# A change to a kernel

A Trainium2 kernel in raw Bass. Each change is traced through the code before it is run; then its result is given, and at the end why.

## The inputs

The reference program's inputs, by name, type and shape:

~~~text
x: float32 [6250, 128]
src: int32 [106250]
dst: int32 [106250]
edge_weight: float32 [106250]
L0_gnn_W1: float32 [257, 128]
L0_gnn_b1: float32 [128]
L0_gnn_W2: float32 [128, 128]
L0_gnn_b2: float32 [128]
L0_gnn_U1: float32 [256, 128]
L0_gnn_c1: float32 [128]
L0_gnn_U2: float32 [128, 128]
L0_gnn_c2: float32 [128]
L1_gnn_factors: float32 [6250, 128]
L1_gnn_Wm: float32 [256, 128]
L1_gnn_bm: float32 [128]
L1_gnn_Wc: float32 [256, 128]
L1_gnn_bc: float32 [128]
L2_gnn_W: float32 [4, 128, 32]
L2_gnn_a_l: float32 [4, 32]
L2_gnn_a_r: float32 [4, 32]
L3_gnn_W_in: float32 [2, 128, 128]
L3_gnn_W_out: float32 [2, 128, 128]
~~~

## The kernel

This version passes the check below. Parts that the changes do not touch are left out, as marked.

~~~python
from contextlib import ExitStack
import concourse.bass as bass
from concourse import mybir
P = 128
E = 106250
N = 6250
F = 128
HEADS = 4
HID = F // HEADS
EB = 512
CT = EB // P
NB = -(-E // EB)
NB += -NB % CT
EP = NB * EB
T = EP // P
TC = -(-T // P)
TL = T - (TC - 1) * P
NG = -(-N // EB)
NT = NG * CT
NP = NT * P
SLOTS = 4
STRETCH = 8
# ... lines 23 to 31 left out
def steps(eng, n, unroll, *pieces):
    last = max(lag for lag, _ in pieces)
    head = -(-(last + unroll) // unroll) * unroll
    main = max(head, n - n % unroll)
    def alone(i):
        for lag, f in pieces:
            if 0 <= i - lag < n:
                f((i - lag) // unroll, (i - lag) % unroll)
    for i in range(min(head, n + last)):
        alone(i)
    if main > head:
        with eng.Fori(head // unroll, main // unroll) as r:
            for u in range(unroll):
                for lag, f in pieces:
                    d = u - lag
                    f(r + d // unroll if d // unroll else r, d % unroll)
    for i in range(main, n + last):
        alone(i)
def gnn_program(nc, a, out):
# ... lines 51 to 55 left out
    def sem(name):
        return ctx.enter_context(nc.semaphore(name))
    def dram(name, shape, dt=F32):
        return nc.dram_tensor(name, shape, dt, kind="Internal").ap()
    with ctx:
        meta_d = dram("edge_meta", [4, EP], BF16)
        weight_d = dram("edge_weight_padded", [1, EP])
        dst_d = dram("dst_rows", [T, P])
        last_dst_d = dram("tile_last_dst", [1, T])
        start_d = dram("row_start", [1, NP + P])
        first_d = dram("receiver_rows", [EP, F])
        recv_d = dram("receiver_table", [NP, F])
        send_d = dram("sender_table", [NP, F])
        factor_d = dram("factor_table", [NP, F])
# ... lines 70 to 72 left out
        ident = sb("ident", [P, P])
# ... lines 74 to 86 left out
        wm = sb("wm", [P, 2, F]); bm = sb("bm", [P, 1]); wc = sb("wc", [P, 2, F]); bc = sb("bc", [P, 1])
# ... lines 88 to 90 left out
        gath_all = sb("gath", [P, 2 * STRETCH, CT, F + HEADS])
        gath = [gath_all[:, s, :, :] for s in range(2 * STRETCH)]
        recv = [sb(f"recv{s}", [P, CT, F]) for s in range(SLOTS)]
        meta = [sb(f"meta{s}", [P, 3, EB], BF16) for s in range(SLOTS)]
        rows = [sb(f"rows{s}", [P, CT, F + HEADS]) for s in range(SLOTS)]
        same = [sb(f"same{s}", [P, CT, P]) for s in range(2)]
        hid = [sb(f"hid{s}", [P, EB]) for s in range(2)]
# ... lines 98 to 114 left out
        bank = [ps(f"bank{k}") for k in range(8)]
        agg, aggT, y_nm, prod = recv[0:2], scan, recv[2:4], [sb(f"prod{s}", [P, EB]) for s in range(2)]
        xT_new, recv_o, firsts = den, same, gath
        v_done = sem("v_done")
        a_done = sem("a_done")
# ... lines 120 to 173 left out
        t_em = sem("t_em"); t_last = sem("t_last"); t_carry = sem("t_carry"); t_dlast = sem("t_dlast"); t_dcarry = sem("t_dcarry")
        t_sum = sem("t_sum"); t_weighted = sem("t_weighted")
        t_scoreT = sem("t_scoreT"); t_lastT = sem("t_lastT"); t_carryT = sem("t_carryT"); t_dlastT = sem("t_dlastT")
        t_dcarryT = sem("t_dcarryT")
        t_sumT = sem("t_sumT")
# ... lines 179 to 184 stand in the diff
            used = {"gath": 0, "x": 0}
            def carve(where, shape, dt=F32):
                n = shape[0] * (shape[1] if len(shape) > 1 else 1)
                words = n if dt != BF16 else n // 2
                flat = gath_all[:, :, :, :].rearrange("p s c f -> p (s c f)") if where == "gath" else x_nm[:, :, :].rearrange("p t f -> p (t f)")
                t = flat[:, used[where]:used[where] + words]
                used[where] += words
                t = t if dt == F32 else t.bitcast(dt)
                return t.rearrange("p (a b) -> p a b", b=shape[1]) if len(shape) > 1 else t
            dst_r, src_r = carve("x", [TC, P], I32), carve("x", [TC, P], I32)
            prev_r = psb("prev_r", [P, TC], I32)
            prev_f = psb("prev_f", [P, TC])
# ... lines 197 to 204 stand in the diff
            tiles = psb("tiles", [P, NT])
            tiles_i = psb("tiles_i", [P, NT], I32)
            inside = psb("inside", [P, NT])
            start_f = psb("start_f", [P, NT])
            end_f = psb("end_f", [P, NT])
            lone = psb("lone", [P, NT])
            start_t = psb("start_t", [NT, P])
            end_t = psb("end_t", [NT, P])
            found = xT[:, :].rearrange("p (t k) -> p t k", k=P)
            filled = sem("prep_filled"); zeroed = sem("prep_zeroed"); zero_ready = sem("prep_zero_ready")
            loaded = sem("prep_loaded"); ident_done = sem("ident_done")
            marked = sem("prep_marked"); written = sem("prep_written"); turned = sem("prep_turned")
            rows_f_ready = sem("prep_rows_f_ready"); p_done = sem("p_done"); turn_free = sem("prep_turn_free")
# ... lines 218 to 224 stand in the diff
            with nc.Block() as block:
                @block.sync
                def _(sp):
                    sp.wait_ge(filled, 3)
                    sp.sem_inc(filled, -3)
                    for r, t in ((dst_r, a["dst"]), (src_r, a["src"])):
                        sp.dma_start(r[:, 0:TC - 1, :], t[0:full * P].rearrange("(c p k) -> p c k", p=P, k=P)).then_inc(loaded, 16)
                        sp.dma_start(r[0:rest, TC - 1, :], t[full * P:(full + rest) * P].rearrange("(p k) -> p k", k=P)).then_inc(loaded, 16)
                        sp.dma_start(r[rest:rest + 1, TC - 1, 0:left], t[E - left:E].rearrange("(p k) -> p k", p=1)).then_inc(loaded, 16)
                    with nc.allow_non_contiguous_dma("one word of each tile"):
                        for c in range(TC):
                            lo, n = (1, P - 1) if c == 0 else (0, P if c < TC - 1 else rest + 1)
# ... lines 237 to 242 stand in the diff
                                   (w2[:, :], a["L0_gnn_W2"]), (b2[:, :], a["L0_gnn_b2"].partition_broadcast(P)),
# ... lines 244 to 250 stand in the diff
                                   (wh[:, :, :], a["L2_gnn_W"].rearrange("k f h -> f k h")),
                                   (al[:, :], a["L2_gnn_a_l"].rearrange("k h -> (k h)").partition_broadcast(P)),
                                   (ar[:, :], a["L2_gnn_a_r"].rearrange("k h -> (k h)").partition_broadcast(P)),
# ... lines 254 to 275 stand in the diff
                    sp.dma_start(start_d[0:1, NP:NP + P], tail[:, :]).then_inc(start_written, 16)
                    sp.wait_ge(start_written, 32)
                    sp.sem_inc(start_written, -32)
# ... lines 279 to 286 stand in the diff
                                    (t_er_free, 1), (t_cb_free, 1), (t_gath_free, 2 * STRETCH)):
                        sp.sem_inc(free, n)
                @block.scalar
# ... lines 290 to 300 stand in the diff
                    pool.memset(src_r[:, TC - 1, :], 0).then_inc(filled, 1)
                    pool.memset(prev_r[:, 1:TC], N).then_inc(p_done, 1)
                    pool.memset(prev_r[:, 0:1], -1).then_inc(p_done, 1)
                    pool.memset(ident[:, :], 0.0).then_inc(p_done, 1)
                    pool.memset(eps[:, :], LN_EPS).then_inc(p_done, 1)
                    pool.memset(over_head[:, :], 0.0).then_inc(p_done, 1)
                    pool.memset(tail[:, :], float(EP)).then_inc(p_done, 1)
                    pool.iota(node_i[:, :], pattern=[[P, NT]], base=0, channel_multiplier=1).then_inc(p_done, 1)
# ... lines 309 to 311 left out
                    pool.affine_select(out=ident[:, :], in_=ident[:, :], compare_op=ALU.not_equal, fill=1.0, base=0,
                                       pattern=[[-1, P]], channel_multiplier=1).then_inc(ident_done, 1)
                    pool.affine_select(out=over_head[:, :], in_=over_head[:, :], compare_op=ALU.not_equal, fill=1.0, base=0,
# ... lines 315 to 317 left out
                    for t in range(NT):
                        pool.indirect_dma_start(out=found[:, t, :], out_offset=None, in_=dst_d[:, :],
                                                in_offset=bass.IndirectOffsetOnAxis(ap=tiles_i[:, t:t + 1], axis=0),
                                                bounds_check=T - 1, oob_is_err=False).then_inc(found_in, 16)
                @block.vector
                def _(v):
                    def chain(ins):
# ... lines 325 to 337 stand in the diff
                    v.tensor_copy(first_dst[:, :], dst_r[:, :, 0]).then_inc(v_done, 1)
# ... lines 339 to 344 stand in the diff
                    v.sem_inc(v_done, -2)
                    chain(v.tensor_scalar(bar[:, :, :], goes[:, :, :], -1.0, BIG, ALU.add, ALU.mult))
                    chain(v.tensor_scalar(begins[:, :, :], goes[:, :, :], -1.0, 1.0, ALU.mult, ALU.add))
                    chain(v.memset(begins[:, :, 0:1], 0.0))
                    for c in range(TC):
                        v.tensor_tensor_scan(rank_f[:, c, :], begins[:, c, :], begins[:, c, :], 0.0, ALU.add, ALU.max).then_inc(v_done, 1)
                    v.wait_ge(v_done, TC)
                    v.sem_inc(v_done, -TC)
                    chain(v.tensor_copy(rank_b[:, :, :], rank_f[:, :, :]))
                    chain(v.tensor_scalar(begins[:, :, :], rank_f[:, :, :], 0.0, None, ALU.is_equal))
                    chain(v.tensor_tensor(begins[:, :, :], begins[:, :, :], goes[:, :, 0:1].to_broadcast([P, TC, P]), ALU.mult))
                    chain(v.tensor_scalar(first_b[:, :, :], begins[:, :, :], -1.0, BIG, ALU.add, ALU.mult))
# ... lines 357 to 359 left out
                    for c in range(TC):
                        n = P if c < TC - 1 else TL
                        v.wait_ge(turned, 1)
                        v.sem_inc(turned, -1)
                        v.tensor_copy(src_cols[:, c * P:c * P + n], bank[c % 2][:, 0:n])
                        v.tensor_copy(rank_cols[:, c * P:c * P + n], bank[c % 2][:, P:P + n]).then_inc(turn_free, 1)
                    v.wait_ge(ident_done, 2)
                    ones_at = over_head[:, :].rearrange("p (t h d) -> p t h d", h=HEADS, d=HID)[:, :, :, 0]
                    chain(v.reduce_sum(tile_of[:, :], ones_at, mybir.AxisListType.X))
                    chain(v.reduce_sum(head_of[:, :], ones_at.rearrange("p t h -> p h t"), mybir.AxisListType.X))
                    v.sem_inc(heads_ready, 1)
                    v.wait_ge(turned, 1)
# ... lines 372 to 391 stand in the diff
                    v.sem_inc(turned, -1)
                    chain(v.tensor_copy(start_t[:, :], bank[2][0:NT, 0:P]))
                    v.sem_inc(start_out, 1)
                    v.wait_ge(turned, 1)
                    v.sem_inc(turned, -1)
                    chain(v.tensor_copy(end_f[:, :], bank[3][:, 0:NT]))
# ... lines 398 to 402 left out
                    chain(v.tensor_scalar(end_f[:, :], end_f[:, :], -1.0, 0.0, ALU.add, ALU.max))
                    chain(v.tensor_copy(end_i[:, :], end_f[:, :]))
                    chain(v.tensor_scalar(lone[:, :], mask[:, :], -FAR, FAR, ALU.mult, ALU.add))
                    chain(v.tensor_tensor(lone[:, :], lone[:, :], start_f[:, :], ALU.add))
                    chain(v.tensor_copy(start_i[:, :], lone[:, :]))
                @block.tensor
                def _(pe):
# ... lines 410 to 412 left out
                    for c in range(TC):
                        if c >= 2:
                            pe.wait_ge(turn_free, 1)
                            pe.sem_inc(turn_free, -1)
                        pe.transpose(bank[c % 2][:, 0:P], src_f[:, c, :], ident[:, :])
                        pe.transpose(bank[c % 2][:, P:2 * P], rank_f[:, c, :], ident[:, :]).then_inc(turned, 1)
# ... lines 419 to 424 stand in the diff
                    pe.wait_ge(end_in, 16)
                    pe.sem_inc(end_in, -16)
                    pe.transpose(bank[3][:, 0:NT], end_t[:, :], ident[0:NT, 0:NT]).then_inc(turned, 1)
# ... lines 428 to 436 stand in the diff
            norm = k in (1, 2, 3, 5)
            turn = k in (0, 1, 2, 3, 6)
            makes_recv = k in (0, 1, 2)
            by_matmul = k in (0, 1, 2, 6)
            wx, wa = {1: (u1[:, 0, :], u1[:, 1, :]), 2: (wc[:, 0, :], wc[:, 1, :]), 4: (w_in[:, 0, :], w_in[:, 1, :]),
                      5: (w_out[:, 0, :], w_out[:, 1, :])}.get(k, (None, None))
            back = u2 if k == 1 else ident
            w_tab = {0: w1[:, 0, :], 2: wh[:, :, :].rearrange("p k h -> p (k h)"), 6: wm[:, 1, :]}.get(k)
            w_recv = {0: w1[:, 1, :], 1: wm[:, 0, :]}.get(k)
            width = F + HEADS if k == 3 else F
            from_d = att_scan_d if k == 3 else scan_d
            to_d = {0: send_d, 2: att_d, 3: send_d, 4: send_d, 6: factor_d}.get(k)
            to_w = F + HEADS if k == 2 else F
            agg_ps, hid_ps, rows_ps, x_ps, tab_ps = bank[0:2], bank[2:4], bank[4:6], bank[6], bank[7]
# ... lines 451 to 453 left out
            groups = [(NG + 1 - s) // 2 for s in range(2)]
            with nc.Block() as block:
                @block.gpsimd
                def _(pool):
                    def gather(q, s):
                        pool.wait_ge(n_gath_free, 1)
                        pool.sem_inc(n_gath_free, -1)
                        pool.tensor_copy(idx[s][:, :], end_i[:, part(q, s, 2, CT)]).then_inc(n_idx, 1)
                        pool.wait_ge(n_idx, 1)
                        pool.sem_inc(n_idx, -1)
                        for c in range(CT):
                            pool.indirect_dma_start(out=gath[s][:, c, 0:width], out_offset=None, in_=from_d[:, :],
                                                    in_offset=bass.IndirectOffsetOnAxis(ap=idx[s][:, c:c + 1], axis=0),
                                                    bounds_check=EP - 1, oob_is_err=False).then_inc(node_got[s], 16)
                    def scatter(q, s):
                        pool.wait_ge(n_recv_sc, 1)
                        pool.sem_inc(n_recv_sc, -1)
                        pool.tensor_copy(idx[2 + s][:, :], start_i[:, part(q, s, 2, CT)]).then_inc(n_idx, 1)
                        pool.wait_ge(n_idx, 1)
                        pool.sem_inc(n_idx, -1)
                        for c in range(CT):
                            pool.indirect_dma_start(out=first_d[:, :],
                                                    out_offset=bass.IndirectOffsetOnAxis(ap=idx[2 + s][:, c:c + 1], axis=0),
                                                    in_=recv_o[s][:, c, :], in_offset=None,
                                                    bounds_check=EP - 1, oob_is_err=False).then_inc(scattered[s], 16)
                    work = [(0, gather)] * gathers + [(7 if gathers else 0, scatter)] * makes_recv
                    if work:
                        steps(pool, NG, 2, *work)
                    if makes_recv:
                        pool.wait_ge(n_recv_all, 1)
                        pool.sem_inc(n_recv_all, -1)
                        for c in range(TC):
                            pool.indirect_dma_start(out=firsts[c % SLOTS][:, c // SLOTS, 0:F], out_offset=None, in_=recv_d[:, :],
                                                    in_offset=bass.IndirectOffsetOnAxis(ap=first_dst[:, c:c + 1], axis=0),
                                                    bounds_check=NP - 1, oob_is_err=False).then_inc(firsts_got, 16)
                @block.sync
                def _(sp):
                    if k in (0, 6):
                        sp.wait_ge(n_load_ready, 1)
                        sp.sem_inc(n_load_ready, -1)
                        x_in, whole = (a["x"] if k == 0 else a["L1_gnn_factors"]), N // P
                        sp.dma_start(x_nm[:, 0:whole, :], x_in[0:whole * P, :].rearrange("(t p) f -> p t f", p=P)).then_inc(n_load, 16)
                        sp.dma_start(x_nm[0:N - whole * P, whole, :], x_in[whole * P:N, :]).then_inc(n_load, 16)
# ... lines 497 to 502 left out
                    def store_receivers(q, s):
                        sp.wait_ge(n_recv, 1)
                        sp.sem_inc(n_recv, -1)
                        sp.dma_start(recv_d[part(q, s, 2, EB), :].rearrange("(t p) f -> p t f", p=P), recv_o[s][:, :, :]).then_inc(n_recv_stored[s], 16)
# ... lines 507 to 509 left out
                    if makes_recv:
                        sp.wait_ge(n_scat_all, 1)
                        sp.sem_inc(n_scat_all, -1)
                        sp.wait_ge(firsts_got, 16 * (firsts_before + TC))
# ... lines 514 to 517 left out
                        sp.wait_ge(n_first_out, 16 * TC)
                        sp.sem_inc(n_first_out, -16 * TC)
                    if k == 5:
                        sp.wait_ge(n_tab, NG)
                        sp.sem_inc(n_tab, -NG)
                        whole = N // P
                        sp.dma_start(out[0:whole * P, :].rearrange("(t p) f -> p t f", p=P), x_nm[:, 0:whole, :]).then_inc(out_done, 16)
                        sp.dma_start(out[whole * P:N, :], x_nm[0:N - whole * P, whole, :]).then_inc(out_done, 16)
                        sp.wait_ge(out_done, 32)
                @block.vector
                def _(v):
                    def chain(ins, n=1):
                        ins.then_inc(v_done, 1)
                        v.wait_ge(v_done, n)
                        v.sem_inc(v_done, -n)
# ... lines 533 to 539 left out
                    def aggregate(q, s):
# ... lines 541 to 549 left out
                        elif k == 3:
# ... lines 551 to 554 left out
                            for c in range(CT):
                                ins = v.tensor_tensor(o[:, c, :].rearrange("p (h d) -> p h d", h=HEADS), g[:, c, :].rearrange("p (h d) -> p h d", h=HEADS),
                                                      h[:, c, :].unsqueeze(2).to_broadcast([P, HEADS, HID]), ALU.mult)
                                ins.then_inc(v_done, 1)
# ... lines 559 to 662 left out
                def _(act):
                    def chain(ins):
                        ins.then_inc(a_done, 1)
                        act.wait_ge(a_done, 1)
                        act.sem_inc(a_done, -1)
                    def keep_aggT(q, s):
# ... lines 669 to 671 left out
                        act.activation(aggT[s][:, :], agg_ps[s][:, :], ACT.Copy).then_inc(n_aggT, 1)
# ... lines 673 to 712 left out
                def _(pe):
                    def turn_agg(q, s):
                        pe.wait_ge(n_agg, 1)
                        pe.sem_inc(n_agg, -1)
                        for c in range(CT):
                            ins = pe.transpose(agg_ps[s][:, c * P:(c + 1) * P], agg[s][:, c, :], ident[:, :])
                        ins.then_inc(n_agg_turned, 1)
                    def product(q, s):
                        pe.wait_ge(n_aggT, 1)
                        pe.sem_inc(n_aggT, -1)
                        pe.matmul(hid_ps[s][:, :], wa, aggT[s][:, :], start=True, stop=False)
                        pe.matmul(hid_ps[s][:, :], wx, xT[:, part(q, s, 2, EB)], start=False, stop=True).then_inc(n_hid_ps, 1)
                    def product_rows(q, s):
# ... lines 726 to 729 left out
                        for c in range(CT):
                            ins = pe.matmul(rows_ps[s][:, c * P:(c + 1) * P], hid[s][:, c * P:(c + 1) * P], back[:, :], start=True, stop=True)
                        ins.then_inc(n_rows_ps, 1)
                    def turn_x(q, s):
# ... lines 734 to 737 left out
                        for c in range(CT):
                            ins = pe.transpose(x_ps[:, c * P:(c + 1) * P], x_new[s][:, c, :], ident[:, :])
                        ins.then_inc(n_x_turned_a, 1)
                    def tables(q, s):
                        pe.wait_ge(n_xT_new, 1)
                        pe.sem_inc(n_xT_new, -1)
                        for w, b, ready in ((w_tab, 7, n_tab_ps), (w_recv, recv_bank, n_recv_ps)):
# ... lines 745 to 748 left out
                            for c in range(CT):
                                ins = pe.matmul(bank[b][:, c * P:(c + 1) * P], xT_new[s][:, c * P:(c + 1) * P], w, start=True, stop=True)
                            ins.then_inc(ready, 1)
# ... lines 752 to 759 left out
        def edge_phase(k):
# ... lines 761 to 766 left out
            with nc.Block() as block:
# ... lines 768 to 780 left out
                def _(sp):
                    def load(q, s):
                        sp.wait_ge(e_meta_free, 1)
                        sp.sem_inc(e_meta_free, -1)
                        lo, hi = marks
                        sp.dma_start(meta[s][:, lo:hi, :], meta_d[lo:hi, part(q, s, SLOTS, EB)].partition_broadcast(P)).then_inc(meta_in[s], 16)
                        if expands:
                            sp.wait_ge(e_recv_free, 1)
                            sp.sem_inc(e_recv_free, -1)
                            sp.dma_start(recv[s][:, :, :], first_d[part(q, s, SLOTS, EB), :].rearrange("(c p) f -> p c f", p=P)).then_inc(recv_in[s], 16)
                            if k == 1:
                                sp.dma_start(wrow[s][:, :], weight_d[:, part(q, s, SLOTS, EB)]).then_inc(recv_in[s], 16)
                    def store(q, s):
                        sp.wait_ge(e_rows, 1)
                        sp.sem_inc(e_rows, -1)
                        sp.dma_start(scan_d[part(q, s, SLOTS, EB), :].rearrange("(c p) f -> p c f", p=P), rows[s][:, :, 0:F]).then_inc(stored[s], 16)
                    steps(sp, NB, SLOTS, (0, load), (5, store))
                @block.tensor
                def _(pe):
                    def senders(q, s):
# ... lines 801 to 809 left out
                        if k >= 4:
                            for c in range(CT):
                                ins = pe.transpose(b[:, c * P:(c + 1) * P], g[:, c, 0:F], ident[:, :])
                            ins.then_inc(e_pre, 1)
# ... lines 814 to 816 left out
                        for c in range(CT):
                            o = b[:, c * P:(c + 1) * P]
                            pe.matmul(o, g[:, c, 0:F], ident[:, :], start=k != 1, stop=False)
                            ins = pe.matmul(o, recv[s][:, c, :], same[s % 2][:, c, :], start=False, stop=k != 1 or c == CT - 1)
                        ins.then_inc(e_pre, 1)
                    def message(q, s):
# ... lines 823 to 826 left out
                        pe.matmul(msg_ps[s % 2][:, :], w2[:, :], hid[s % 2][:, :], start=True, stop=True).then_inc(e_msg, 1)
                    def turn_back(q, s):
# ... lines 829 to 832 left out
                        for c in range(CT):
                            ins = pe.transpose(back_ps[s % 2][:, c * P:(c + 1) * P], scan[s % 2][:, c * P:(c + 1) * P], ident[:, :])
                        ins.then_inc(e_back, 1)
                    steps(pe, NB, SLOTS, (0, senders), *[(1, message)] * (k == 1), (3 if expands else 2, turn_back))
                @block.scalar
                def _(act):
                    def chain(ins):
                        ins.then_inc(a_done, 1)
                        act.wait_ge(a_done, 1)
                        act.sem_inc(a_done, -1)
                    def indices(q, s):
                        act.activation(idx[s][:, :], src_cols[:, part(q, s, SLOTS, CT)], ACT.Copy).then_inc(e_idx, 1)
# ... lines 845 to 855 left out
                    def keep_rows(q, s):
# ... lines 857 to 862 left out
                        ins = act.activation(rows[s][:, :, 0:F], back_ps[s % 2][:, :].rearrange("p (c f) -> p c f", f=F), ACT.Copy)
# ... lines 864 to 875 left out
                def _(v):
                    def chain(ins):
                        ins.then_inc(v_done, 1)
                        v.wait_ge(v_done, 1)
                        v.sem_inc(v_done, -1)
                    def same_receiver(q, s):
# ... lines 882 to 885 left out
                        v.tensor_tensor(same[s % 2][:, :, :], meta[s][:, 1, :].rearrange("p (c e) -> p c e", e=P),
                                        rank_cols[:, part(q, s, SLOTS, CT)].unsqueeze(2).to_broadcast([P, CT, P]), ALU.is_equal).then_inc(e_same, 1)
# ... lines 888 to 912 left out
        def attention_phase():
            U, SB = 2 * STRETCH, STRETCH
            fac_ps, wv_ps, back_ps, er_ps, cb = bank[0:2], bank[2:4], bank[4:6], bank[6], bank[7]
            R = SB * CT
            with nc.Block() as block:
# ... lines 918 to 930 left out
                def _(sp):
# ... lines 932 to 934 left out
                    with nc.allow_non_contiguous_dma("one word of each tile"):
                        sp.dma_start(last_bar[:, :], meta_d[3, :].rearrange("(t e) -> t e", e=P)[:, P - 1].partition_broadcast(HEADS)).then_inc(t_marks, 16)
                    def load(q, s):
                        sp.wait_ge(e_meta_free, 1)
                        sp.sem_inc(e_meta_free, -1)
                        sp.dma_start(meta[s % SLOTS][:, 1:2, :], meta_d[1:2, part(q, s, U, EB)].partition_broadcast(P)).then_inc(meta_in[s % SLOTS], 16)
                        sp.wait_ge(e_recv_free, 1)
                        sp.sem_inc(e_recv_free, -1)
                        sp.dma_start(recv[s % SLOTS][:, :, :], first_d[part(q, s, U, EB), :].rearrange("(c p) f -> p c f", p=P)).then_inc(recv_in[s % SLOTS], 16)
                    def store(q, s):
                        sp.wait_ge(e_rows, 1)
                        sp.sem_inc(e_rows, -1)
                        sp.dma_start(att_scan_d[part(q, s, U, EB), :].rearrange("(c p) f -> p c f", p=P), rows[s % SLOTS][:, :, :]).then_inc(stored[s % SLOTS], 16)
                    steps(sp, NB, U, (0, load), (13, store))
                @block.tensor
                def _(pe):
                    def receiver_scores(q, s):
# ... lines 952 to 957 left out
                        for c in range(CT):
                            ins = pe.matmul(er_ps[:, c * HEADS:(c + 1) * HEADS], same[s % 2][:, c, :], recv[s % SLOTS][:, c, 0:F:HID], start=True, stop=True)
                        ins.then_inc(t_er, 1)
                    def stretch(q, s):
# ... lines 962 to 968 left out
                        pe.transpose(cb[:, 0:P], em[b][:, :], ident[:, :]).then_inc(t_scoreT, 1)
# ... lines 970 to 986 left out
                        pe.transpose(cb[:, 0:P], sum_c[:, :], ident[:, :]).then_inc(t_sumT, 1)
                    def turn_weighted(q, s):
# ... lines 989 to 992 left out
                        for c in range(CT):
                            ins = pe.transpose(wv_ps[s % 2][:, c * P:(c + 1) * P], gath[s][:, c, 0:F], ident[:, :])
                        ins.then_inc(e_msg, 1)
                        pe.wait_ge(e_pre_free, 1)
                        pe.sem_inc(e_pre_free, -1)
                        for c in range(CT):
                            t = (s % SB) * CT + c
                            ins = pe.matmul(fac_ps[s % 2][:, c * P:(c + 1) * P], over_head[:, t * P:(t + 1) * P], factor_c[s // SB][:, :], start=True, stop=True)
                        ins.then_inc(e_pre, 1)
                    def turn_back(q, s):
# ... lines 1003 to 1006 left out
                        for c in range(CT):
                            ins = pe.transpose(back_ps[s % 2][:, c * P:(c + 1) * P], scan[s % 2][:, c * P:(c + 1) * P], ident[:, :])
                        ins.then_inc(e_back, 1)
                    steps(pe, NB, U, (0, receiver_scores), (1, stretch), (9, turn_weighted), (11, turn_back))
                @block.scalar
                def _(act):
                    def chain(ins):
                        ins.then_inc(a_done, 1)
                        act.wait_ge(a_done, 1)
                        act.sem_inc(a_done, -1)
                    def indices(q, s):
                        act.activation(idx[s][:, :], src_cols[:, part(q, s, U, CT)], ACT.Copy).then_inc(t_idx, 1)
                    def stretch(q, s):
# ... lines 1020 to 1024 left out
                        act.activation(weight_c[:, :], below_c[:, :], ACT.Exp, scale=-1.0).then_inc(a_done, 1)
                        act.activation(factor_c[b][:, :], drop_c[:, :], ACT.Exp, scale=-1.0).then_inc(a_done, 1)
                        act.wait_ge(a_done, 2)
                        act.sem_inc(a_done, -2)
# ... lines 1029 to 1043 left out
                    def keep_rows(q, s):
# ... lines 1045 to 1050 left out
                        act.activation(rows[s % SLOTS][:, :, 0:F], back_ps[s % 2][:, :].rearrange("p (c f) -> p c f", f=F), ACT.Copy).then_inc(a_done, 1)
                        lo = (s % SB) * CT * HEADS
                        act.activation(rows[s % SLOTS][:, :, F:F + HEADS], sum_em[s // SB][:, lo:lo + CT * HEADS].rearrange("p (c h) -> p c h", h=HEADS), ACT.Copy).then_inc(a_done, 1)
                        act.wait_ge(a_done, 2)
                        act.sem_inc(a_done, -2)
# ... lines 1056 to 1062 left out
                def _(v):
                    def chain(ins):
                        ins.then_inc(v_done, 1)
                        v.wait_ge(v_done, 1)
                        v.sem_inc(v_done, -1)
                    v.wait_ge(t_marks, 16 * (2 * HEADS + 1))
                    v.sem_inc(t_marks, -(16 * (2 * HEADS + 1)))
                    def same_receiver(q, s):
# ... lines 1071 to 1074 left out
                        v.tensor_tensor(same[s % 2][:, :, :], meta[s % SLOTS][:, 1, :].rearrange("p (c e) -> p c e", e=P),
                                        rank_cols[:, part(q, s, U, CT)].unsqueeze(2).to_broadcast([P, CT, P]), ALU.is_equal).then_inc(e_same, 1)
                    def scores(q, s):
# ... lines 1078 to 1082 left out
                        lo = (s % SB) * CT * HEADS
# ... lines 1084 to 1087 left out
                    def stretch(q, s):
# ... lines 1089 to 1102 left out
                        chain(v.tensor_tensor_scan(max_carry[:, 1:R + 1], last_bar[:, part(q, b, 2, R)], cb[0:HEADS, P:P + R], max_carry[:, 0:1], ALU.add, ALU.max))
# ... lines 1104 to 1111 left out
                        chain(v.scalar_tensor_tensor(max_c[:, 1:P + 1], first, max_c[:, 0:1], max_in[:, :], ALU.add, ALU.max))
                        v.scalar_tensor_tensor(below_c[:, :], max_c[:, 1:P + 1], -1e9, scoreT, ALU.max, ALU.subtract).then_inc(v_done, 1)
                        v.scalar_tensor_tensor(drop_c[:, :], max_c[:, 0:P], -1e9, bar, ALU.max, ALU.add).then_inc(v_done, 1)
# ... lines 1115 to 1120 left out
                        v.tensor_tensor_scan(sum_in[:, :], factor_c[b][:, :], weight_c[:, :], 0.0, ALU.mult, ALU.add).then_inc(v_done, 1)
                        v.tensor_tensor_scan(left_c[:, :], factor_c[b][:, :], zero_c[:, :], 1.0, ALU.mult, ALU.add).then_inc(v_done, 1)
# ... lines 1123 to 1135 left out
                        chain(v.tensor_tensor_scan(sum_carry[:, 1:R + 1], last_c[:, R:2 * R], last_c[:, 0:R], sum_carry[:, 0:1], ALU.mult, ALU.add))
# ... lines 1137 to 1144 left out
                        chain(v.scalar_tensor_tensor(sum_c[:, :], left_c[:, :], carried[:, 0:1], sum_in[:, :], ALU.mult, ALU.add))
                        v.sem_inc(t_sum, 1)
                    def weigh(q, s):
                        lo = (s % SB) * CT * HEADS
                        w = weight_em[s // SB][:, lo:lo + CT * HEADS].rearrange("p (c h) -> p c h", h=HEADS).unsqueeze(3).to_broadcast([P, CT, HEADS, HID])
                        wh_rows = gath[s][:, :, 0:F].rearrange("p c (h d) -> p c h d", h=HEADS)
                        v.tensor_tensor(wh_rows, wh_rows, w, ALU.mult).then_inc(t_weighted, 1)
                    def add_up(q, s):
# ... lines 1153 to 1155 left out
                        v.sem_inc(e_hid, -1)
                        v.wait_ge(e_scan_free, 1)
                        v.sem_inc(e_scan_free, -1)
                        chain(v.tensor_tensor_scan(scan[s % 2][:, :], fac_ps[s % 2][:, :], hid[s % 2][:, :], scan[1 - s % 2][:, EB - 1:EB], ALU.mult, ALU.add))
                        v.sem_inc(e_pre_free, 1)
# ... lines 1161 to 1167 stand in the diff
                attention_phase()
            else:
                edge_phase(k)
            node_phase(k)
_INS = ['x', 'src', 'dst', 'edge_weight', 'L0_gnn_W1', 'L0_gnn_b1', 'L0_gnn_W2', 'L0_gnn_b2', 'L0_gnn_U1', 'L0_gnn_c1',
        'L0_gnn_U2', 'L0_gnn_c2', 'L1_gnn_factors', 'L1_gnn_Wm', 'L1_gnn_bm', 'L1_gnn_Wc', 'L1_gnn_bc', 'L2_gnn_W',
        'L2_gnn_a_l', 'L2_gnn_a_r', 'L3_gnn_W_in', 'L3_gnn_W_out']
def kernel(**inputs):
# ... lines 1176 to 1185 left out
    out = nc.dram_tensor("out_0_dram", (N, F), F32, kind="ExternalOutput").ap()
# ... lines 1187 to 1189 left out
~~~

## The check

Each version is built for the chip and then run in the instruction-level simulator with its race detector on. The run must end, and the outputs must be finite and agree with the reference within bounds. A version can fail by a data race, a semaphore race, a deadlock, NaN or inf, wrong values, a read of memory that it has not written, or a refusal by the build. The simulator fills memory that was never written with NaN and refuses most reads of bytes that still belong to an earlier tile. The race detector takes semaphore waits and drains, with what follows from them, as order. Queue order serves between TensorE's matmuls and transposes, except in the row-tile case below; on another engine it does not order a compute instruction's write after an earlier compute instruction's read, whatever the distance. It also counts as data races, when nothing orders them, two engines on one PSUM bank and 32-partition quadrant, reads included; two matmuls from different row tiles of one tiling mode into one bank and quadrant; and two Pool instructions in which different Q7 cores both read or both write the same 16 partitions, the cores being counted from each operand's start partition. A wait on an engine's compute instruction covers its earlier compute instructions. Most reads of SBUF or PSUM bytes last written under another tensor's name are refused, padding included.

## Change 1, to the kernel above

~~~diff
--- before.py
+++ after.py
@@ -179,6 +179,9 @@
         t_below = sem("t_below"); t_exp_v = sem("t_exp_v")
         t_exp_p = sem("t_exp_p")
         e_idx_free = sem("e_idx_free")
+        def part(q, s, unroll, n):
+            lo = q * (unroll * n) + s * n
+            return slice(lo, lo + n) if isinstance(q, int) else bass.ds(lo, n)
         with ExitStack() as pctx:
             def psb(name, shape, dt=F32):
                 return pctx.enter_context(nc.sbuf_tensor(name, shape, dt))
@@ -197,8 +200,8 @@
             goes, bar, rank_b, first_b = (carve("x", [TC, P], BF16) for _ in range(4))
             begins = carve("x", [TC, P])
             dst_f, src_f, rank_f = carve("gath", [TC, P]), carve("gath", [TC, P]), carve("gath", [TC, P])
-            zeros = carve("gath", [EP * F // P // 32])
-            lasts, junk = carve("gath", [T]), carve("gath", [T])
+            zeros = carve("gath", [EP * F // P // (2 * NG)])
+            lasts, junk = carve("gath", [T]), (carve("gath", [T]), carve("x", [T]))
             node_i = psb("node_i", [P, NT], I32)
             node_f = psb("node_f", [P, NT])
             tail = psb("tail", [1, P])
@@ -218,7 +221,12 @@
             dst_written = sem("prep_dst_written"); lasts_in = sem("prep_lasts_in"); tiles_ready = sem("prep_tiles_ready")
             found_in = sem("prep_found_in"); start_ready = sem("prep_start_ready"); start_out = sem("prep_start_out")
             start_written = sem("prep_start_written"); end_in = sem("prep_end_in"); back_ready = sem("prep_back_ready")
-            weights_in = sem("weights_in"); heads_ready = sem("prep_heads_ready")
+            weights_in = sem("weights_in"); heads_ready = sem("prep_heads_ready"); dst_ready = sem("prep_dst_ready")
+            wm_in = sem("wm_in"); fac_in = [sem(f"fac_in{s}") for s in range(SLOTS)]
+            fac_last = same[0]; fac_last_ready = sem("fac_last_ready")
+            fac_turned = sem("fac_turned"); fac_tab = sem("fac_tab")
+            facT = sem("facT"); fac_bank_free = sem("fac_bank_free")
+            fac_stored = [sem(f"fac_stored{s}") for s in range(2)]
             full = (TC - 1) * P
             rest = E // P - full
             left = E % P
@@ -237,6 +245,7 @@
                             first = (c * P + lo - 1) * P
                             sp.dma_start(prev_r[lo:lo + n, c:c + 1],
                                          a["dst"][first:first + n * P].rearrange("(p k) -> p k", k=P)[:, P - 1:P]).then_inc(loaded, 16)
+                    sp.dma_start(wm[:, :, :], a["L1_gnn_Wm"].rearrange("(t p) n -> p t n", p=P)).then_inc(wm_in, 16)
                     for t, src in ((w1[:, 0, :], a["L0_gnn_W1"][0:F, :]), (w1[:, 1, :], a["L0_gnn_W1"][F:2 * F, :]),
                                    (w1w[:, :], a["L0_gnn_W1"][2 * F:2 * F + 1, :]),
                                    (b1[:, :], a["L0_gnn_b1"].rearrange("(p o) -> p o", o=1)),
@@ -244,7 +253,6 @@
                                    (u1[:, :, :], a["L0_gnn_U1"].rearrange("(t p) n -> p t n", p=P)),
                                    (c1[:, :], a["L0_gnn_c1"].rearrange("(p o) -> p o", o=1)),
                                    (u2[:, :], a["L0_gnn_U2"]), (c2[:, :], a["L0_gnn_c2"].partition_broadcast(P)),
-                                   (wm[:, :, :], a["L1_gnn_Wm"].rearrange("(t p) n -> p t n", p=P)),
                                    (bm[:, :], a["L1_gnn_bm"].rearrange("(p o) -> p o", o=1)),
                                    (wc[:, :, :], a["L1_gnn_Wc"].rearrange("(t p) n -> p t n", p=P)),
                                    (bc[:, :], a["L1_gnn_bc"].rearrange("(p o) -> p o", o=1)),
@@ -254,22 +262,26 @@
                                    (w_in[:, :, :], a["L3_gnn_W_in"].rearrange("t p n -> p t n")),
                                    (w_out[:, :, :], a["L3_gnn_W_out"].rearrange("t p n -> p t n"))):
                         sp.dma_start(t, src).then_inc(weights_in, 16)
+                    sp.wait_ge(dst_ready, 1)
+                    sp.sem_inc(dst_ready, -1)
+                    for c in range(TC):
+                        n = P if c < TC - 1 else TL
+                        sp.dma_start(dst_d[c * P:c * P + n, :], dst_f[0:n, c, :]).then_inc(dst_written, 16)
+                        with nc.allow_non_contiguous_dma("one word of each tile"):
+                            sp.dma_start(last_dst_d[0, c * P:c * P + n].rearrange("(p o) -> p o", o=1),
+                                         dst_f[0:n, c, P - 1:P]).then_inc(dst_written, 16)
+                    sp.wait_ge(dst_written, 32 * TC)
+                    sp.sem_inc(dst_written, -32 * TC)
+                    sp.dma_start(lasts[:, :], last_dst_d[0, :].partition_broadcast(P)).then_inc(lasts_in, 16)
                     sp.wait_ge(marked, 1)
                     sp.sem_inc(marked, -1)
                     for c in range(TC):
                         n = P if c < TC - 1 else TL
                         at = slice(c * P * P, (c * P + n) * P)
-                        sp.dma_start(dst_d[c * P:c * P + n, :], dst_f[0:n, c, :]).then_inc(dst_written, 16)
-                        with nc.allow_non_contiguous_dma("one word of each tile"):
-                            sp.dma_start(last_dst_d[0, c * P:c * P + n].rearrange("(p o) -> p o", o=1),
-                                         dst_f[0:n, c, P - 1:P]).then_inc(dst_written, 16)
                         for m, r in enumerate((goes, rank_b, bar, first_b)):
                             sp.dma_start(meta_d[m, at].rearrange("(p k) -> p k", k=P), r[0:n, c, :]).then_inc(written, 16)
                     sp.dma_start(weight_d[0:1, E:EP], zeros[0:1, 0:EP - E]).then_inc(written, 16)
                     sp.dma_start(weight_d[0, 0:E].rearrange("(p k) -> p k", k=1250), a["edge_weight"].rearrange("(p k) -> p k", k=1250)).then_inc(written, 16)
-                    sp.wait_ge(dst_written, 32 * TC)
-                    sp.sem_inc(dst_written, -32 * TC)
-                    sp.dma_start(lasts[:, :], last_dst_d[0, :].partition_broadcast(P)).then_inc(lasts_in, 16)
                     sp.wait_ge(start_out, 1)
                     sp.sem_inc(start_out, -1)
                     sp.dma_start(start_d[0, 0:NP].rearrange("(t p) -> t p", p=P), start_t[:, :]).then_inc(start_written, 16)
@@ -279,8 +291,8 @@
                     sp.dma_start(end_t[:, :], start_d[0, 1:NP + 1].rearrange("(t p) -> t p", p=P)).then_inc(end_in, 16)
                     sp.wait_ge(written, 16 * (4 * TC + 2))
                     sp.sem_inc(written, -(16 * (4 * TC + 2)))
-                    sp.wait_ge(weights_in, 16 * 19)
-                    sp.sem_inc(weights_in, -16 * 19)
+                    sp.wait_ge(weights_in, 16 * 18)
+                    sp.sem_inc(weights_in, -16 * 18)
                     for free, n in ((n_gath_free, 2), (n_agg_free, 2), (n_rows_free, 2), (n_x_bank_free, 1), (n_bank_free[7], 1), (n_bank_free[5], 1),
                                     (e_gath_free, SLOTS), (e_recv_free, SLOTS), (e_meta_free, SLOTS), (e_same_free, 2),
                                     (e_pre_free, 2), (e_hid_free, 2), (e_msg_free, 2), (e_scan_free, 2), (e_back_free, 2),
@@ -290,11 +302,47 @@
                 def _(act):
                     act.wait_ge(zero_ready, 1)
                     act.sem_inc(zero_ready, -1)
-                    z = first_d.rearrange("(p k r) f -> k p (r f)", p=P, k=32)
-                    for k in range(32):
-                        act.dma_start(z[k], zeros[:, :]).then_inc(zeroed, 16)
-                    act.wait_ge(zeroed, 16 * 32)
-                    act.sem_inc(zeroed, -16 * 32)
+                    act.sem_inc(fac_bank_free, 1)
+                    fac = a["L1_gnn_factors"]
+                    z = first_d.rearrange("(p k r) f -> p k (r f)", p=P, k=2 * NG)
+                    def fill(q, s):
+                        if not (isinstance(q, int) and q == 0 and s == 0):
+                            act.wait_ge(zeroed, 32)
+                            act.sem_inc(zeroed, -32)
+                        for j in range(2):
+                            lo = q * (2 * SLOTS) + (2 * s + j)
+                            z_at = z[:, lo:lo + 1, :] if isinstance(q, int) else z[:, bass.ds(lo, 1), :]
+                            act.dma_start(z_at, zeros.unsqueeze(1)).then_inc(zeroed, 16)
+                    def load(q, s):
+                        if isinstance(q, int) and q * SLOTS + s == NG - 1:
+                            act.wait_ge(fac_last_ready, 1)
+                            act.sem_inc(fac_last_ready, -1)
+                            act.dma_start(fac_last[0:N % EB, 0, :], fac[N - N % EB:N, :]).then_inc(fac_in[s], 16)
+                        else:
+                            act.dma_start(recv[s][:, :, :], fac[part(q, s, SLOTS, EB), :].rearrange("(t p) f -> p t f", p=P)).then_inc(fac_in[s], 16)
+                    def keep_turned(q, s):
+                        act.wait_ge(fac_turned, 1)
+                        act.sem_inc(fac_turned, -1)
+                        act.activation(hid[s % 2][:, :], bank[5 + s % 2][:, :], ACT.Copy).then_inc(facT, 1)
+                    def store(q, s):
+                        if not (isinstance(q, int) and q == 0 and s < 2):
+                            act.wait_ge(fac_stored[s % 2], 16)
+                            act.sem_inc(fac_stored[s % 2], -16)
+                        act.wait_ge(fac_tab, 1)
+                        act.sem_inc(fac_tab, -1)
+                        act.activation(rows[s % 2][:, :, 0:F], bank[7][:, :].rearrange("p (t f) -> p t f", f=F), ACT.Copy).then_inc(a_done, 1)
+                        act.wait_ge(a_done, 1)
+                        act.sem_inc(a_done, -1)
+                        act.sem_inc(fac_bank_free, 1)
+                        act.dma_start(factor_d[part(q, s, SLOTS, EB), :].rearrange("(t p) f -> p t f", p=P), rows[s % 2][:, :, 0:F]).then_inc(fac_stored[s % 2], 16)
+                    steps(act, NG, SLOTS, (0, load), (0, fill), (3, keep_turned), (4, store))
+                    act.wait_ge(zeroed, 32)
+                    act.sem_inc(zeroed, -32)
+                    for s in range(2):
+                        act.wait_ge(fac_stored[s], 16)
+                        act.sem_inc(fac_stored[s], -16)
+                    act.wait_ge(fac_bank_free, 1)
+                    act.sem_inc(fac_bank_free, -1)
                 @block.gpsimd
                 def _(pool):
                     pool.memset(dst_r[:, TC - 1, :], N).then_inc(filled, 1)
@@ -325,13 +373,15 @@
                         ins.then_inc(v_done, 1)
                         v.wait_ge(v_done, 1)
                         v.sem_inc(v_done, -1)
+                    chain(v.memset(zeros[:, :], 0.0))
+                    v.sem_inc(zero_ready, 1)
+                    chain(v.memset(fac_last[:, :, :], 0.0))
+                    v.sem_inc(fac_last_ready, 1)
                     for s in range(2):
                         chain(v.memset(scan[s][:, :], 0.0))
                     chain(v.memset(zero_c[:, :], 0.0))
                     chain(v.memset(max_carry[:, :], 0.0))
                     chain(v.memset(sum_carry[:, :], 0.0))
-                    chain(v.memset(zeros[:, :], 0.0))
-                    v.sem_inc(zero_ready, 1)
                     v.wait_ge(loaded, 16 * (6 + TC))
                     v.tensor_copy(dst_f[:, :, :], dst_r[:, :, :]).then_inc(v_done, 1)
                     v.tensor_copy(prev_f[:, :], prev_r[:, :]).then_inc(v_done, 1)
@@ -339,6 +389,7 @@
                     v.tensor_copy(node_f[:, :], node_i[:, :]).then_inc(v_done, 1)
                     v.wait_ge(v_done, 4)
                     v.sem_inc(v_done, -4)
+                    v.sem_inc(dst_ready, 1)
                     v.tensor_tensor(goes[:, :, 1:P], dst_f[:, :, 1:P], dst_f[:, :, 0:P - 1], ALU.is_equal).then_inc(v_done, 1)
                     v.tensor_tensor(goes[:, :, 0], dst_f[:, :, 0], prev_f[:, :], ALU.is_equal).then_inc(v_done, 1)
                     v.wait_ge(v_done, 2)
@@ -372,20 +423,28 @@
                     v.sem_inc(turned, -1)
                     chain(v.tensor_copy(head_ofT[:, :], bank[4][0:HEADS, 0:P]))
                     v.wait_ge(lasts_in, 16)
-                    with v.Fori(0, NT) as t:
-                        v.tensor_scalar(junk[:, :], lasts[:, :], node_f[:, bass.ds(t, 1)], None, ALU.is_lt, ALU.add,
-                                        accum_out=tiles[:, bass.ds(t, 1)]).then_inc(v_done, 1)
-                        v.wait_ge(v_done, 1)
-                        v.sem_inc(v_done, -1)
+                    v.sem_inc(v_done, 1)
+                    with v.Fori(0, NT // 2) as q:
+                        for u in range(2):
+                            v.wait_ge(v_done, 1)
+                            v.sem_inc(v_done, -1)
+                            v.tensor_scalar(junk[u][:, :], lasts[:, :], node_f[:, bass.ds(q * 2 + u, 1)], None, ALU.is_lt, ALU.add,
+                                            accum_out=tiles[:, bass.ds(q * 2 + u, 1)]).then_inc(v_done, 1)
+                    v.wait_ge(v_done, 1)
+                    v.sem_inc(v_done, -1)
                     chain(v.tensor_scalar(tiles[:, :], tiles[:, :], float(T - 1), None, ALU.min))
                     chain(v.tensor_copy(tiles_i[:, :], tiles[:, :]))
                     v.sem_inc(tiles_ready, 1)
                     v.wait_ge(found_in, 16 * NT)
-                    with v.Fori(0, NT) as t:
-                        v.tensor_scalar(junk[:, 0:P], found[:, bass.ds(t, 1), :], node_f[:, bass.ds(t, 1)], None, ALU.is_lt, ALU.add,
-                                        accum_out=inside[:, bass.ds(t, 1)]).then_inc(v_done, 1)
-                        v.wait_ge(v_done, 1)
-                        v.sem_inc(v_done, -1)
+                    v.sem_inc(v_done, 1)
+                    with v.Fori(0, NT // 2) as q:
+                        for u in range(2):
+                            v.wait_ge(v_done, 1)
+                            v.sem_inc(v_done, -1)
+                            v.tensor_scalar(junk[u][:, 0:P], found[:, bass.ds(q * 2 + u, 1), :], node_f[:, bass.ds(q * 2 + u, 1)], None, ALU.is_lt, ALU.add,
+                                            accum_out=inside[:, bass.ds(q * 2 + u, 1)]).then_inc(v_done, 1)
+                    v.wait_ge(v_done, 1)
+                    v.sem_inc(v_done, -1)
                     chain(v.scalar_tensor_tensor(start_f[:, :], tiles[:, :], float(P), inside[:, :], ALU.mult, ALU.add))
                     v.sem_inc(start_ready, 1)
                     v.wait_ge(turned, 1)
@@ -419,6 +478,24 @@
                     pe.wait_ge(heads_ready, 1)
                     pe.sem_inc(heads_ready, -1)
                     pe.transpose(bank[4][0:HEADS, 0:P], head_of[:, :], ident[:, :]).then_inc(turned, 1)
+                    pe.wait_ge(wm_in, 16)
+                    pe.sem_inc(wm_in, -16)
+                    def turn(q, s):
+                        pe.wait_ge(fac_in[s], 16)
+                        pe.sem_inc(fac_in[s], -16)
+                        t = fac_last if isinstance(q, int) and q * SLOTS + s == NG - 1 else recv[s]
+                        for c in range(CT):
+                            ins = pe.transpose(bank[5 + s % 2][:, c * P:(c + 1) * P], t[:, c, :], ident[:, :])
+                        ins.then_inc(fac_turned, 1)
+                    def product(q, s):
+                        pe.wait_ge(facT, 1)
+                        pe.sem_inc(facT, -1)
+                        pe.wait_ge(fac_bank_free, 1)
+                        pe.sem_inc(fac_bank_free, -1)
+                        for c in range(CT):
+                            ins = pe.matmul(bank[7][:, c * P:(c + 1) * P], hid[s % 2][:, c * P:(c + 1) * P], wm[:, 1, :], start=True, stop=True)
+                        ins.then_inc(fac_tab, 1)
+                    steps(pe, NG, SLOTS, (0, turn), (1, product))
                     pe.wait_ge(start_ready, 1)
                     pe.sem_inc(start_ready, -1)
                     pe.transpose(bank[2][0:NT, 0:P], start_f[:, :], ident[:, :]).then_inc(turned, 1)
@@ -428,9 +505,6 @@
                     pe.wait_ge(turn_free, 2)
                     pe.sem_inc(turn_free, -2)
         started = {"node": 0, "scatter": 0, "firsts": 0, "edge": 0}
-        def part(q, s, unroll, n):
-            lo = q * (unroll * n) + s * n
-            return slice(lo, lo + n) if isinstance(q, int) else bass.ds(lo, n)
         def node_phase(k):
             gathers = 1 <= k <= 5
             dense = k in (1, 2, 4, 5)
@@ -1161,7 +1235,6 @@
                         v.sem_inc(e_hid_free, 1)
                         v.sem_inc(e_scan, 1)
                     steps(v, NB, U, (0, same_receiver), (1, scores), (1, stretch), (9, weigh), (10, add_up))
-        node_phase(6)
         node_phase(0)
         for k in range(1, 6):
             if k == 3:
~~~

### Trace

1. The hunks, in order.
 - `part` moves above the prep block.
 - `zeros` becomes `EP * F // P // (2 * NG)` words, and `junk` becomes a pair, one in gath and one in x.
 - New semaphores are `dst_ready`, `wm_in`, `fac_in[4]`, `fac_last_ready`, `fac_turned`, `fac_tab`, `facT`, `fac_bank_free` and `fac_stored[2]`; `fac_last` is `same[0]`.
 - The `wm` load leaves the list for its own semaphore, so the `weights_in` wait goes from 19 to 18.
 - The `dst_d`, `last_dst_d` and `lasts` DMAs move before `marked`, behind `dst_ready`.
 - ScalarE gets a pipeline of load, fill, keep_turned and store over recv, hid, rows and banks 5 to 7.
 - VectorE: the `zeros` memset moves first, `fac_last` is memset, `dst_ready` is raised, and the two counting loops are unrolled by 2.
 - TensorE gets turn and product.
 - `node_phase(6)` goes.

2. Constants: NB = 208, EP = 106496, T = 832, TC = 7, TL = 64, NG = 13, NT = 52, NP = 6656.

3. Does the carve fit? gath holds 16·4·132 = 8448 words. The three [7, 128] tensors take 2688, `zeros` takes 106496/26 = 4096, `lasts` 832 and `junk[0]` 832: 8448 exactly, so it fits with nothing over. In x, 1792 + 4·448 + 896 = 4480, and `junk[1]` ends at 5312. The line `x_nm[0:N - whole * P, whole, :]` with whole = 48 shows at least 49·128 = 6272 words. No piece overlaps another.

4. Does the fill cover `first_d`? `(p k r) f` with p = 128, k = 26 gives r = 32, so r·f = 4096, equal to `zeros`. The index `q * (2 * SLOTS) + (2 * s + j)` is 2i + j for i = 0 to 12, hence 0 to 25. Both sides are [128, 1, 4096]. The first fill does not wait; each later one takes 32, which only both DMAs together can reach; the closing wait takes the last pair.

5. `steps` on ScalarE: last = 4, head = 8, main = 12. Trips 0 to 7 are plain, the Fori makes one trip for 8 to 11, and 12 to 16 are plain. Item 12 is thus loaded with q = 3, s = 0 as integers, so the `NG - 1` branch is taken. On TensorE, last = 1, head = 8, main = 12, so item 12 is plain there too and picks `fac_last`. In the Fori, lag 3 with u = 0 gives d = -3, slot 1 and r - 1, which is item 5.

6. Can load(i) overwrite `recv[s]` while turn(i-4) reads it? ScalarE runs keep_turned(i-4) at step i-1, and it waits on `fac_turned`. The counter falls by one per wait and TensorE raises it in item order, so that wait means turn(i-4) is complete; load(4) follows keep_turned(0), load(8) follows keep_turned(4). For `fac_in[s]`, TensorE's -16 comes before the transposes whose completion admits the next load, so no two loads share a count.

7. The last load: `fac_last` is memset under `chain`, then `fac_last_ready` rises, then the DMA fills 6250 - 6144 = 106 rows at c = 0, then `fac_in[0]` admits the transposes. The rest is zero, so no NaN enters. Could the `same[0]` memset meet another user? No other printed prep line touches `same`.

8. Banks 5 and 6: turn(i) writes `bank[5 + s % 2]`. TensorE ran product(i-2) at step i-1, behind `facT` from keep_turned(i-2), which read that bank. The Trainium skill's PSUM page asks for ordering by bank and quadrant between two engines; this wait provides it, and adjacent items use different banks. Other printed prep work uses banks 0 to 4.

9. `hid`: keep_turned(i) writes `hid[i % 2]` at ScalarE step i+3. Step i+2 ended with store(i-2), which waited for `fac_tab` of product(i-2), the old reader. The read-before-write order therefore rests on a semaphore.

10. Bank 7: product(0) uses the initial token; product(i) waits for the token that store(i-1) gives after its copy passes `a_done`. Tokens are 1 + 13, product takes 13, and the last is taken by ScalarE after `fac_tab` has proved product(12) past its decrement. `rows[i % 2]` is rewritten only after `fac_stored` from item i-2; items 11 and 12 are drained by the closing waits.

11. Is there a cycle? store(j-4) needs product(j-4), which needs keep_turned(j-4) and store(j-5), both from ScalarE step j-1. keep_turned(j-3) needs turn(j-3), which stands behind product(j-5) and its load. All lie earlier. TensorE reaches this section after its 7 transpose pairs and the head transpose, whose VectorE partners do not wait on ScalarE. VectorE later waits for `turned` behind `start_ready`, but TensorE finishes the factor work without VectorE. No printed wait closes a ring.

12. Values: `bank[7]` chunk c is `hid` chunk transposed times `wm[:, 1, :]`, matching `w_tab` for phase 6 in `tables`. Load and store both use `(t p) f -> p t f`, so node lo + c·128 + p returns to its own row. `wm_in` covers the weight, and the earlier transposes already use `ident`. Rows 6250 to 6655 become zero.

13. The moved DMAs: `dst_ready` rises after `v_done` 4, which covers the `dst_f` copy; later printed VectorE lines only read `dst_f`. `dst_written` gets 14·16 = 224, equal to 32·TC, before `lasts` is loaded. The gather from `dst_d` still follows `tiles_ready`, which follows `lasts_in`. `written` keeps 4·7 + 2 = 30 DMAs.

14. The unrolled loops: does dropping the trailing wait leave two writes unordered? `v.sem_inc(v_done, 1)` seeds one token; each trip takes it before its instruction and the instruction returns it. So trip 1 waits for trip 0, the next pair starts behind trip 1, and the final wait covers item 51. 26·2 = 52. `tiles` and `inside` are read only after it. Each output stays within its half of `junk`.

15. Removing `node_phase(6)`: its table is now written in prep, and `fac_stored` is waited for before the block ends. Phase 0 has its own load behind `n_load_ready`, a branch shared with 6. How the padding of `x_nm` is cleared stands in lines left out, as do the counter starts, so nothing printed shows a dependency on phase 6 having run. The total of semaphores cannot be formed; 13 are added.

16. Weighing: no printed line gives a failure. The riskiest new access is ScalarE's rewrite of `hid[s % 2]` beside product, closed by `act.wait_ge(fac_tab, 1)` in the preceding step's store; next is the exactly full gath carve, closed by the sum 8448. What remains is the unseen part of phase 0. The forecast is that the version will pass.

Verdict before the run: it passes the check (chance of passing: 85 in 100).

### Result

The version passed the check.

## Why change 1 passed

A near version failed with a data race:

~~~text
RaceCondition: Single-core race (core 0)
WRITE(gath) without proper synchronization with prior op WRITE(gath) which is DVE instruction #46, but this WRITE is only synchronized with DVE instructions through #45.
[cut]
~~~

From that version to this one:

~~~diff
--- before.py
+++ after.py
@@ -202,5 +202,5 @@
             dst_f, src_f, rank_f = carve("gath", [TC, P]), carve("gath", [TC, P]), carve("gath", [TC, P])
             zeros = carve("gath", [EP * F // P // (2 * NG)])
-            lasts, junk = carve("gath", [T]), carve("gath", [T])
+            lasts, junk = carve("gath", [T]), (carve("gath", [T]), carve("x", [T]))
             node_i = psb("node_i", [P, NT], I32)
             node_f = psb("node_f", [P, NT])
@@ -424,18 +424,26 @@
                     chain(v.tensor_copy(head_ofT[:, :], bank[4][0:HEADS, 0:P]))
                     v.wait_ge(lasts_in, 16)
-                    with v.Fori(0, NT) as t:
-                        v.tensor_scalar(junk[:, :], lasts[:, :], node_f[:, bass.ds(t, 1)], None, ALU.is_lt, ALU.add,
-                                        accum_out=tiles[:, bass.ds(t, 1)]).then_inc(v_done, 1)
-                    v.wait_ge(v_done, NT)
-                    v.sem_inc(v_done, -NT)
+                    v.sem_inc(v_done, 1)
+                    with v.Fori(0, NT // 2) as q:
+                        for u in range(2):
+                            v.wait_ge(v_done, 1)
+                            v.sem_inc(v_done, -1)
+                            v.tensor_scalar(junk[u][:, :], lasts[:, :], node_f[:, bass.ds(q * 2 + u, 1)], None, ALU.is_lt, ALU.add,
+                                            accum_out=tiles[:, bass.ds(q * 2 + u, 1)]).then_inc(v_done, 1)
+                    v.wait_ge(v_done, 1)
+                    v.sem_inc(v_done, -1)
                     chain(v.tensor_scalar(tiles[:, :], tiles[:, :], float(T - 1), None, ALU.min))
                     chain(v.tensor_copy(tiles_i[:, :], tiles[:, :]))
                     v.sem_inc(tiles_ready, 1)
                     v.wait_ge(found_in, 16 * NT)
-                    with v.Fori(0, NT) as t:
-                        v.tensor_scalar(junk[:, 0:P], found[:, bass.ds(t, 1), :], node_f[:, bass.ds(t, 1)], None, ALU.is_lt, ALU.add,
-                                        accum_out=inside[:, bass.ds(t, 1)]).then_inc(v_done, 1)
-                    v.wait_ge(v_done, NT)
-                    v.sem_inc(v_done, -NT)
+                    v.sem_inc(v_done, 1)
+                    with v.Fori(0, NT // 2) as q:
+                        for u in range(2):
+                            v.wait_ge(v_done, 1)
+                            v.sem_inc(v_done, -1)
+                            v.tensor_scalar(junk[u][:, 0:P], found[:, bass.ds(q * 2 + u, 1), :], node_f[:, bass.ds(q * 2 + u, 1)], None, ALU.is_lt, ALU.add,
+                                            accum_out=inside[:, bass.ds(q * 2 + u, 1)]).then_inc(v_done, 1)
+                    v.wait_ge(v_done, 1)
+                    v.sem_inc(v_done, -1)
                     chain(v.scalar_tensor_tensor(start_f[:, :], tiles[:, :], float(P), inside[:, :], ALU.mult, ALU.add))
                     v.sem_inc(start_ready, 1)
~~~

The two VectorE counting loops were the place most easily broken. Every trip writes a scratch `junk`, and nothing in queue order counts as separating those writes.

In the near version the loop body held no wait: `v.wait_ge(v_done, NT)` came only after the Fori, and every trip wrote the one `junk`, carved from gath. The message reports a `WRITE(gath)` against an earlier `WRITE(gath)` by DVE #46, with order known only through #45. It names no code lines; likely these are two neighbouring trips of the first loop.

In the passing version, `v.sem_inc(v_done, 1)` seeds one token, and `v.wait_ge(v_done, 1)` with `v.sem_inc(v_done, -1)` stands before each `tensor_scalar`, which gives the token back on completion. With a single token every instruction waits for its predecessor, so the waits alone order the writes; the second `junk` buffer is not needed for that. The kernel before the change had the same wait after each instruction.

The deciding rule, that two VectorE writes to the same bytes need proper synchronization (here a wait), comes from the message. The Trainium skill's VectorE page says the DRAIN does not make a same-engine read-after-write safe; it does not treat this write pair. The near version on a chip: not run.

The trace in hindsight. Step 14 decided it: "trip 1 waits for trip 0" is the order that the near version lacked, though step 16 ranked the `hid` rewrite and the full gath carve as riskier.

One false step: step 11 says "TensorE finishes the factor work without VectorE". ScalarE waits on `zero_ready` before its pipeline and on `fac_last_ready` before load 12, and VectorE raises both. They come first in its program, so no ring forms.

Step 13's "follows `tiles_ready`" rests on a left-out wait on Pool. Step 15 left open the `x_nm` padding, the counter starts and the semaphore total; the pass settles these for the simulator.

To carry over. When a VectorE loop's waits are moved or batched, check the scratch output that every trip overwrites as well as the result column: each rewrite needs a wait covering the previous one, or an explicit drain between them.
